# A change to a kernel

A Trainium2 kernel in raw Bass. Each change is traced through the code before it is run; then its result is given, and at the end why.

## The inputs

From the reference program:

~~~python
kernel_name = 'mk_vit_tower_d2_tok_img256_r4_cf2a62'
~~~

The reference program's inputs, by name, type and shape:

~~~text
x: float32 [4, 64, 64, 64]
L0_tok_qkv_w: float32 [192, 64]
L0_tok_qkv_b: float32 [192]
L0_tok_proj_w: float32 [64, 64]
L0_tok_proj_b: float32 [64]
L0_attn_W_qkv: float32 [192, 64]
L0_attn_W_proj: float32 [64, 64]
L0_attn_b_proj: float32 [64]
L0_attn_temperature: float32 [1]
L0_ffn_route_id: int32 [64]
L0_ffn_Wi: float32 [128, 64]
L0_ffn_bi: float32 [128]
L0_ffn_Wr: float32 [2, 16, 128, 128]
L0_ffn_br: float32 [2, 16, 128]
L0_ffn_Ws: float32 [2, 1, 128, 128]
L0_ffn_bs: float32 [2, 1, 128]
L0_ffn_Wo: float32 [64, 128]
L0_ffn_bo: float32 [64]
L1_attn_Wqkv: float32 [64, 192]
L1_attn_bqkv: float32 [192]
L1_ffn_weight: float32 [1, 8, 64, 64]
L1_ffn_proj_w: float32 [8, 64]
L1_ffn_proj_b: float32 [8]
L1_ffn_scale: float32 [1, 1, 64]
~~~

## The kernel

This version passes the check below. Parts that the changes do not touch are left out, as marked.

~~~python
from contextlib import ExitStack
import numpy as np
import concourse.bass as bass
from concourse import mybir
F32 = mybir.dt.float32
BF16 = mybir.dt.bfloat16
I32 = mybir.dt.int32
ALU = mybir.AluOpType
ACT = mybir.ActivationFunctionType
AX = mybir.AxisListType
P = 128
B, H, W, C = 4, 64, 64, 64
NH, HD = 8, 8
TOK = B * H * W
TILES = TOK // P
WIN = 8
QP = 4
NQ = QP * QP
HALF = 3
KS = QP + 2 * HALF
NKL = KS * KS
NKT = WIN * WIN
NC = W // QP
GUARD = 16
EDGES = GUARD + HALF * W
# ... lines 26 to 32 left out
NG = 8
# ... lines 34 to 44 left out
def shape_tables():
# ... lines 46 to 48 left out
    half = HD // 2
# ... lines 50 to 59 left out
    own = (np.arange(P)[:, None] == np.arange(P)[None, :] + 2 * HD) & (use < 2)[None, :]
# ... lines 61 to 80 left out
    t["edge"] = np.tile(edge.reshape(STRIPS, 2, 8, NKL)[:, :, :, order].reshape(STRIPS, 2, 8 * NKL), (B, 1, 1))
    far = np.abs(np.arange(KS)[:, None] - HALF - np.arange(QP)[None, :]) > HALF
    mask = np.zeros((2, C, NH, QP, QP), np.float32)
# ... lines 84 to 87 left out
    mask = mask.reshape(P, P)
    t["m_init"], t["q_rows"] = np.ascontiguousarray(mask.T), -mask
    i = np.arange(P, dtype=np.float64)
    t["decay"] = np.where(i[None, :] >= i[:, None], ALPHA ** -(i[:, None] + 1), 0.0).astype(np.float32)
# ... lines 92 to 102 stand in the diff
    t["decay_k"] = (ALPHA ** (P - 1 - i))[:, None].astype(np.float32)
    return t
def build(nc, a, out):
    ctx = ExitStack()
    with ctx:
        def sb(name, shape, dt=F32):
            return ctx.enter_context(nc.sbuf_tensor(name, shape, dt))
        def sem(name):
            return ctx.enter_context(nc.semaphore(name))
        bank = {n: ctx.enter_context(nc.psum_tensor("ps_" + n, [P, 512], F32)) for n in ("T", "J1", "AV", "OT")}
# ... lines 113 to 127 left out
        w_i, b_i = sb("w_i", [P, HID]), sb("b_i", [P, 1])
        experts = sb("experts", [P, NLAY, NEXP + 1, HID + 1])
        shared = sb("shared", [P, NLAY, HID + 1])
# ... lines 131 to 137 stand in the diff
        route_i, route_f, route_ok, route_x = sb("route_i", [1, 64], I32), sb("route_f", [1, 64]), sb("route_ok", [1, 64]), sb("route_x", [1, 64], I32)
        minus_half = sb("minus_half", [P, 4])
        zeros = sb("zeros", [C, 4 * C])
        xT = sb("xT", [P, 2, 512])
        t_cos, t_sin, rot = sb("t_cos", [P, 512]), sb("t_sin", [P, 512]), sb("rot", [P, 2, 512])
        prob1, rec1, aT1 = sb("prob1", [P, 4, 512]), sb("rec1", [P, 256]), sb("aT1", [P, 512])
        top1, top1_T = sb("top1", [P, 4, 32]), sb("top1_T", [P, P], BF16)
        tile_a, tile_b = sb("tile_a", [P, 2, 1024]), sb("tile_b", [P, 2, 1024])
        q_block, v_patch = tile_a, tile_b[0:NKL, :, :].rearrange("k a (p c) -> k a p c", c=C)
        key_st, key_patch, key_rows = sb("key_st", [P, KS * W + 8]), sb("key_patch", [P, 2, 8 * NKL]), sb("key_rows", [P, 2, 8 * NKL])
# ... lines 148 to 151 left out
        xn, minus_mean, shift = sb("xn", [P, 2, C]), sb("minus_mean", [P, 2]), sb("shift_pre", [P, 2])
        xnp = sb("xnp", [P, 2, 256])
        kpad, q_sb, v_sb = sb("kpad", [C, 2, QP * W]), sb("q_sb", [P, 2, 256]), sb("v_sb", [P, 2, 2, C])
        xfgT, xrT = sb("xfgT", [P, 256]), sb("xrT", [P, 256])
        ln_sb = {}
        for n, t in (("pre", 2), ("ffn", 2), ("ret", 2), ("bin", 2)):
            ln_sb[n] = (sb("stats_" + n, [P, t, 6]), sb("mv_" + n, [P, t, 2]), sb("veps_" + n, [P, t]), sb("rstd_" + n, [P, t]))
        xn_fg, xn_r = sb("xn_fg", [P, 2, P]), sb("xn_r", [P, 2, P])
        keep = sb("keep", [P, 2, NSTRIP])
        hidT = sb("hidT", [P, 3, 256])
        w_exp = sb("w_exp", [P, NLAY, HID + 1])
        ud3, kd3, v3, sd3 = sb("ud3", [P, 256]), sb("kd3", [P, 2, P]), sb("v3", [P, 2, C]), sb("sd3", [P, 2, P])
        state = sb("state", [P, 4, C])
        xs = sb("xs", [P, 256], BF16)
# ... lines 166 to 178 stand in the diff
        s_shared = sem("shared_expert_made")
        s_qk = sem("query_key_product")
        s_const = sem("constants_made")
# ... lines 182 to 184 left out
        s_placed = sem("gate_weights_placed")
        s_gate_w = sem("gate_weights_in")
        s_clear = sem("gate_rows_cleared")
        s_bias = sem("window_bias")
        def named(prefix, *names):
            return {n: sem(prefix + "_" + n) for n in names}
        def times(count, most=None):
            if isinstance(count, int):
                return max(min(count, most) if most else count, 0) + 1
            return count + 1
        s_settled = sem("settled")
        def settle(eng):
            eng.sem_inc(s_settled, 1)
        T1 = named("tok", "x_in0", "x_in1", "qk_ps", "rope_mul", "rope", "k_ps", "k_sb", "v_ps", "v_sb", "max_ps", "max_done", "top_ps", "top_sb",
                   "scores", "exp_done", "av_done", "rec_done", "attn_out", "proj", "h_done")
        T2 = named("loc", "q_in", "k_in", "edge_in0", "edge_in1", "v_in0", "v_in1", "q_block", "k_patch", "max_ps", "max_done", "maxT", "negmax",
                   "scores", "exp_done", "av_done", "rec_done", "attn_out", "proj", "h_done")
        L = named("pre", "stats", "mv", "veps", "rstd", "minus_mean", "shift", "xn", "xT_ps", "xT_sb", "kq_ps", "v_ps", "k_sb", "q_sb", "v_sb", "stored0", "stored1",
# ... lines 203 to 209 stand in the diff
            return count + 1 + CREDIT
        s_tok = [bank["S0"], bank["S1"], bank["J2"], bank["MX"]]
        k_tok = [tile_a[:, par, :].rearrange("k (w n) -> k w n", w=WIN) for par in range(2)]
        v_tok = [tile_b[:, par, :].rearrange("k (p s h e) -> k p s h e", p=4, s=2, h=4) for par in range(2)]
# ... lines 214 to 216 left out
        def rows_of(x):
            return slice(C * x, C * (x + 1))
# ... lines 219 to 221 left out
        def inside(i):
            return i if not isinstance(i, int) or 0 <= i < NSTRIP else None
# ... lines 224 to 253 left out
        def pairs(eng, part, end=1):
# ... lines 255 to 268 left out
        def value_rows(i, group):
            first, n = ((0, QP), (1, 3), (NC - 1, 3))[group]
            src = v_d[bass.ds(i * (QP * W) + GUARD + first, NC), :]
            return bass.AP(src.tensor, src.offset, [[W * C, KS], [NC * C, n], [1, NC * C]])
        def value_keys(par, group):
            at, n = ((0, QP), (QP * KS, 3), (7 * KS, 3))[group]
            return v_patch[at:at + KS * n, par, :, :].rearrange("k a c -> k (a c)")
        block = ctx.enter_context(nc.Block())
        @block.sync
        def _(sp):
# ... lines 279 to 281 left out
            later = [(q_mask[:, :], a["q_mask"]), (ones_h[:, :, :], a["ones_h"]), (q_rows[:, :], a["q_rows"]), (m_sb[:, :], a["m_init"]),
                     (decay[:, :], a["decay"]), (decay_q[:, :], a["decay_q"]), (key_rows[:, 0, :], a["key_rows"]),
                     (key_rows[:, 1, :], a["key_rows"]), (decay_k[:, :], a["decay_k"]), (w_kq2[:, :], a["w_kq2"]), (w_v2[:, :], a["w_v2"]),
# ... lines 285 to 291 stand in the diff
            def x_in(i, par):
                sp.wait_ge(T1["v_ps"], times(i - 1))
                sp.dma_start(xT[:, par, :], a["x"][bass.ds(i, 1), :, :].rearrange("a r n -> (a r) n")).then_inc(T1["x_in%d" % par], 16)
            for signal in T1.values():
                sp.sem_inc(signal, 1)
            x_in(0, 0)
            for dst, src in loads:
                sp.dma_start(dst, src).then_inc(s_w, 16)
            for n, (dst, src) in enumerate(later):
                sp.dma_start(dst, src).then_inc(s_later, 16)
                if n % 8 == 7 and n < 24:
                    x_in(n // 8 + 1, (n // 8 + 1) % 2)
            with sp.Fori(2, NT // 2) as j:
                x_in(j * 2, 0)
                x_in(j * 2 + 1, 1)
            sp.wait_ge(s_const, NCONST)
            for at in (0, FLAT - EDGES):
                sp.dma_start(k_d[:, at:at + EDGES], zeros[:, 0:EDGES]).then_inc(L["padded"], 16)
                sp.dma_start(v_d[at:at + EDGES, :].rearrange("n c -> (n c)").rearrange("(p n) -> p n", p=C), zeros[:, 0:EDGES]).then_inc(L["padded"], 16)
            def store_rows(m, par):
                at = bass.ds(m * (QP * W) + EDGES, QP * W)
                sp.wait_ge(L["k_sb"], times(m + 1))
                settle(sp)
                sp.dma_start(k_d[:, at], kpad[:, par, :]).then_inc(L["stored%d" % par], 16)
                sp.wait_ge(L["q_sb"], times(m + 1))
                settle(sp)
                sp.dma_start(q_d[bass.ds(m, 1), :, :].rearrange("t (x c) n -> c (t x) n", c=C),
                             q_sb[C:P, par, :].rearrange("c (a n) -> c a n", n=P)).then_inc(L["stored%d" % par], 16)
                sp.wait_ge(L["v_sb"], times(m + 1))
                settle(sp)
                sp.dma_start(v_d[at, :].rearrange("(p t) c -> p (t c)", t=2), v_sb[:, par, :, :].rearrange("p t c -> p (t c)")).then_inc(L["stored%d" % par], 16)
            def stored(pair, par):
                sp.wait_ge(L["stored%d" % par], times((pair + 1) * 48))
            def keys_in(i):
# ... lines 326 to 331 left out
                sp.dma_start(q_st[:, :], q_d[bass.ds(i, 1), :, :].rearrange("a r n -> (a r) n")).then_inc(T2["q_in"], 16)
            def edge_in(i, par):
                sp.wait_ge(T2["scores"], credited((i - 1) * 2))
                settle(sp)
                sp.dma_start(key_rows[EDGE[0]:C + EDGE[1] + 1, par, :], a["edge"][bass.ds(i, 1), :, :].rearrange("a x n -> (a x) n")).then_inc(T2["edge_in%d" % par], 16)
# ... lines 337 to 357 left out
            def weights_in(i):
                sp.wait_ge(FF["hid_sb"], times(i * 3))
                settle(sp)
                e = sp.value_load(route_x[0:1, bass.ds(i, 1)], min_val=0, max_val=NEXP)
                sp.dma_start(w_exp[:, :, :], experts[:, :, bass.ds(e, 1), :].rearrange("p l a n -> p l (a n)")).then_inc(FF["w_in"], 16)
            def store(i):
                sp.wait_ge(BN["y"], times(i + 1))
                settle(sp)
# ... lines 366 to 375 stand in the diff
                p, g = inside(j - 7), inside(j - 4)
                if p is not None:
                    store(p)
                if g is not None:
# ... lines 380 to 385 stand in the diff
        def _(gp):
            fills = [(tile_b[:, :, :], 0.0), (top1[:, :, :], 0.0), (ones_32[:, :, :], 0.0),
                     (ones_32[0:C, 0, 0:HD], 1.0), (ones_32[0:C, 1, HD:2 * HD], 1.0), (ones_32[C:P, 0, 2 * HD:3 * HD], 1.0),
                     (ones_32[C:P, 1, 3 * HD:4 * HD], 1.0), (experts[:, :, NEXP:NEXP + 1, :], 0.0), (xnp[:, :, :], 0.0), (xn_fg[:, :, :], 0.0),
                     (xn_r[:, :, :], 0.0), (xn_r[:, :, C:C + 1], 1.0), (kd3[:, :, :], 0.0), (minus_half[:, :], -0.5), (zeros[:, :], 0.0),
                     (kpad[:, :, :], 0.0), (state[:, :, :], 0.0), (w_parts[:, :, :, :, :], 0.0)]
# ... lines 392 to 395 left out
            for n, (dst, value) in enumerate(fills):
                if n:
                    gp.wait_ge(s_const, n)
                gp.memset(dst, value).then_inc(s_const, 1)
            gp.wait_ge(s_const, NCONST)
            def tok_turned(i, par):
# ... lines 402 to 404 left out
                gp.tensor_tensor(rot[:, par, :], t_cos[:, :], t_sin[:, :], ALU.add).then_inc(T1["rope"], 1)
# ... lines 406 to 408 left out
            gp.tensor_tensor(shared[:, :, 0:HID], shared[:, :, 0:HID],
                             ident[:, :].rearrange("p (a n) -> p a n", a=1).broadcast_to((P, NLAY, P)), ALU.add).then_inc(s_shared, 1)
            gp.wait_ge(s_shared, 1)
            for l in range(NLAY):
# ... lines 413 to 415 left out
                gp.tensor_tensor(experts[:, l, :, :], experts[:, l, :, :],
                                 shared[:, l, :].rearrange("p (a n) -> p a n", a=1).broadcast_to((P, NEXP + 1, HID + 1)), ALU.add).then_inc(s_prep, 1)
# ... lines 418 to 426 left out
            def inv_std(name, q, i):
                _, _, veps, rstd = ln_sb[name]
                gp.wait_ge(q["veps"], times(i + 1))
                gp.tensor_tensor(rstd[:, :], veps[:, :], minus_half[:, 0:veps.shape[1]], ALU.pow).then_inc(q["rstd"], 1)
            def pre_std(m):
                gp.wait_ge(L["xn"], times(m * 2))
                inv_std("pre", L, m)
                _, _, _, rstd = ln_sb["pre"]
# ... lines 435 to 441 left out
            def bias_rows(m):
                gp.wait_ge(L["xn"], times((m + 1) * 2))
                settle(gp)
                gp.tensor_tensor(h[:, bass.ds(m * 2, 2), :], h[:, bass.ds(m * 2, 2), :],
                                 bias2[:, :].rearrange("p (a c) -> p a c", a=1).broadcast_to((P, 2, C)), ALU.add).then_inc(L["biased"], 1)
            def strip_patches(i, par):
# ... lines 448 to 450 left out
                gp.tensor_tensor(q_block[:, par, :].rearrange("c (p h q) -> c p h q", h=NH, q=NQ),
                                 q_st[:, :].rearrange("c (p a q) -> c p a q", a=1, q=NQ).broadcast_to((P, 8, NH, NQ)),
                                 q_mask[:, :].rearrange("c (a h e) -> c a h e", a=1, e=1).broadcast_to((P, 8, NH, NQ)),
                                 ALU.mult).then_inc(T2["q_block"], 1)
# ... lines 455 to 466 left out
            def strip(j, par):
# ... lines 468 to 473 left out
                    strip_patches(i + 2, par)
                if not isinstance(m, int) or m < NS:
# ... lines 476 to 485 stand in the diff
                    inv_std("bin", BN, b)
                if e is not None:
                    inv_std("ffn", FF, e)
                    gp.wait_ge(FF["xn"], times((e + 1) * 2))
                    settle(gp)
                    gp.tensor_tensor(h[:, bass.ds(e * 2, 2), :], h[:, bass.ds(e * 2, 2), :],
                                     b_o[:, :].rearrange("p (a c) -> p a c", a=1).broadcast_to((P, 2, C)), ALU.add).then_inc(FF["biased"], 1)
# ... lines 493 to 496 left out
        def _(pe):
# ... lines 498 to 504 left out
            pe.matmul(bank["AV"][:, 0:C], b_v1[:, :], w_p1[:, :], start=True, stop=True).then_inc(s_bias, 1)
            pe.wait_ge(s_bias, 2)
            def tok_qk(i, pair, par):
                pe.wait_ge(T1["x_in%d" % par], times((pair + 1) * 16))
# ... lines 509 to 513 left out
            def tok_keys(i, par):
                pe.wait_ge(T1["rope"], times(i + 1))
                settle(pe)
                for half, name in enumerate(("T", "J1")):
                    at = slice(256 * half, 256 * (half + 1))
                    pe.matmul(bank[name][:, at], key_shift[:, :], rot[:, par, at], start=True, stop=True).then_inc(T1["k_ps"], 1)
            def tok_v(i, par):
# ... lines 521 to 523 left out
                for p in range(4):
                    for ab in range(2):
                        for e in range(2):
                            at = 256 + (p * 2 + ab) * 32
# ... lines 528 to 547 left out
            def tok_scores(i, par):
                pe.wait_ge(T1["top_sb"], times(i + 1))
                settle(pe)
                for p in range(4):
# ... lines 552 to 554 left out
                    for ab in range(2):
                        at = slice((p * 2 + ab) * NKT, (p * 2 + ab + 1) * NKT)
# ... lines 557 to 560 left out
            def tok_values(i, par):
# ... lines 562 to 569 left out
                for p in range(4):
                    for ab in range(2):
                        for j in range(4):
                            at = slice((p * 2 + ab) * NKT, (p * 2 + ab + 1) * NKT)
# ... lines 574 to 576 left out
            def tok_project(i):
# ... lines 578 to 581 left out
                for y in range(4):
                    for y2 in range(2):
                        for ab in range(2):
                            at = 32 * (2 * y2 + ab)
# ... lines 586 to 636 left out
            def peak(j, par, g):
# ... lines 638 to 647 left out
                for u in range(4):
                    for x in range(2):
                        at = 4 * g + u
# ... lines 651 to 658 left out
            def scores(j, par, g):
# ... lines 660 to 664 left out
                for u in range(4):
                    for x in range(2):
                        at = 4 * g + u
                        pe.matmul(s_loc[x][0:NKL, u * P:(u + 1) * P], top_half(key_rows[rows_of(x), par, at * NKL:(at + 1) * NKL]), mT[rows_of(x), par, :],
                                  start=True, stop=False)
                    for x in range(2):
                        at = 4 * g + u
# ... lines 672 to 674 left out
            def values(j, par, g):
# ... lines 676 to 684 left out
                for hd in range(4):
                    for x in range(2):
                        for e in range(2):
                            m = slice(32 * (2 * x + e), 32 * (2 * x + e + 1))
                            at = prob1[0:NKL, 2 * g + x, :].rearrange("k (p h r c) -> k h p r c", p=4, h=NH, r=QP)[:, 4 * e + hd, :, :, :]
                            pe.matmul(sums[m, 4 * g:4 * g + 4, :, :], ones_h[0:NKL, hd, :], at, start=hd == 0, stop=hd == 3)
                for u in range(4):
                    for x in range(2):
                        for e in range(2):
                            m = slice(32 * (2 * x + e), 32 * (2 * x + e + 1))
                            at = prob1[0:NKL, 2 * g + x, u * P + C * e:u * P + C * (e + 1)].rearrange("k (a r c) -> k a r c", a=4, r=QP)
                            mm = pe.matmul(attn[m, 4 * g + u, :, :, :], v_patch[:, par, 8 * x + 4 * g + u, 32 * e:32 * (e + 1)], at, start=True, stop=True)
                mm.then_inc(T2["av_done"], 1)
            def project(i, taken):
# ... lines 699 to 703 left out
                for t in range(2):
                    for a4 in range(4):
                        for r in (2 * t, 2 * t + 1):
                            for x in range(2):
                                at = C * (r % 2) + 32 * x
# ... lines 709 to 743 left out
            pe.matmul(bank["AV"][:, C:C + P], w_qT[:, :], w_kT[:, :], start=True, stop=True).then_inc(s_qk, 1)
            def strips(j, par):
                f, r, g, n, q, p = (inside(j - k) for k in (1, 2, 4, 5, 6, 7))
                turns = min(max(j, 0), NSTRIP + 3) if isinstance(j, int) else j
# ... lines 748 to 757 stand in the diff
                        pe.wait_ge(BN["clip"], times(q + 1))
                    else:
                        pe.wait_ge(BN["sign"], times(q * 7 + (k if k else 1)))
                def reduce(q, pair):
                    if pair == 0:
                        signed(q, 0)
# ... lines 764 to 772 stand in the diff
                        pe.wait_ge(BN["xg"], times(2))
                    else:
                        signed(q - 1, 7)
# ... lines 776 to 778 left out
                if f is not None or g is not None:
                    if f is not None:
                        pe.wait_ge(FF["xn"], times((f + 1) * 2))
                    if g is not None:
                        pe.wait_ge(BN["xn"], times((g + 1) * 2))
                        pe.wait_ge(BN["gates"], times(g))
                    if p is not None:
                        pe.wait_ge(BN["ys"], times(p))
# ... lines 787 to 797 left out
                if f is not None or g is not None:
# ... lines 799 to 801 left out
                    if g is not None:
                        pe.wait_ge(BN["xs"], times(g + 1))
# ... lines 804 to 806 left out
                    if g is not None:
                        pe.matmul(bank["T"][:, 0:256], w_gate[C:P, :], xfgT[C:P, :], start=True, stop=True).then_inc(BN["g_ps"], 1)
                if q is not None:
                    pe.wait_ge(BN["ysum"], times(q))
                    reduce(q, 0)
                if r is not None:
                    pe.wait_ge(RT["xn"], times((r + 1) * 2))
# ... lines 814 to 835 left out
                if p is not None:
                    pe.wait_ge(BN["ysum"], times(p + 1))
                    pe.wait_ge(BN["ys"], times(p))
                    pe.wait_ge(FF["xT_sb"], times(turns))
                    if g is not None:
# ... lines 841 to 847 stand in the diff
                    weights(5, par, unit(5, par))
                    reduce(q, 1)
                if f is not None:
# ... lines 851 to 853 left out
                if g is not None:
                    if q is not None:
                        signed(q, 4)
                    pe.wait_ge(BN["xs"], times(g + 1))
                    if isinstance(g, int) and g == 0:
                        pe.wait_ge(s_placed, 3)
# ... lines 860 to 862 left out
                    mm.then_inc(BN["x_ps"], 1)
# ... lines 864 to 883 left out
                if g is not None:
                    pe.wait_ge(BN["xg"], times(g + 1))
# ... lines 886 to 892 left out
                        pe.matmul(bank["OT"][:, 256 + t * C:256 + (t + 1) * C], sd3[:, t, :], v3[:, t, :], start=True, stop=False)
                        mm = pe.matmul(bank["OT"][:, 256 + t * C:256 + (t + 1) * C], ud3[:, t * P:(t + 1) * P], state[:, 2 * par + t, :], start=False, stop=True)
                    mm.then_inc(RT["out_ps"], 1)
# ... lines 896 to 903 stand in the diff
                    weights(0, 1 - par, ring(8, par))
            staggered(pe, strips)
        @block.scalar
        def _(act):
# ... lines 908 to 910 left out
            def tok_v(i, par):
                act.wait_ge(T1["v_ps"], times(i + 1))
                act.wait_ge(T1["av_done"], times(i - 1))
                for ab in range(2):
                    for e in range(2):
                        at = HD * (2 * e + ab)
                        act.activation(v_tok[par][rows_of(e), :, ab, :, at:at + HD],
                                       bank["OT"][rows_of(e), 256:512].rearrange("k (p s h d) -> k p s h d", p=4, s=2, d=HD)[:, :, ab, :, :], ACT.Copy).then_inc(T1["v_sb"], 1)
            def tok(j, par):
# ... lines 920 to 922 left out
                act.activation(top1_T[:, :], s_tok[3][:, 0:P], ACT.Copy, scale=-1.0).then_inc(T1["top_sb"], 1)
# ... lines 924 to 934 left out
            def pre_norm(m):
                _, mv, _, rstd = ln_sb["pre"]
# ... lines 937 to 1008 left out
            def strips(j, par):
                f, r, g, q, p = (inside(j - k) for k in (1, 2, 4, 6, 7))
                def sign(k):
                    act.wait_ge(BN["w_ps"], times(q * 8 + k + 1))
                    act.wait_ge(BN["y_part"], times(q * 4 + k // 2 - 1))
                    act.activation(sgn[:, k % 4, :], unit(k, par)[:, :], ACT.Sign).then_inc(BN["sign"], 1)
                if q is not None:
                    sign(0)
# ... lines 1017 to 1023 stand in the diff
                if g is not None:
                    act.wait_ge(BN["x_ps"], times(g))
                    act.activation(xs[:, :], bank["T"][:, 0:256], ACT.Sign).then_inc(BN["xs"], 1)
                if q is not None:
                    sign(2)
# ... lines 1029 to 1031 left out
                if r is not None:
                    act.wait_ge(RT["xT_ps"], times(r + 1))
                    act.activation(xrT[:, :], bank["OT"][:, 0:256], ACT.Copy).then_inc(RT["xT_sb"], 1)
                if q is not None:
                    sign(3)
# ... lines 1037 to 1041 left out
                if r is not None:
                    act.wait_ge(RT["ud"], times(r + 1))
                    act.activation(v3[:, :, :], bank["OT"][:, 256:384].rearrange("p (t c) -> p t c", t=2), ACT.Copy).then_inc(RT["v"], 1)
# ... lines 1045 to 1054 left out
        def _(dve):
            def moments(name, q, i, src):
                stats, mv, veps, _ = ln_sb[name]
# ... lines 1058 to 1065 left out
                dve.tensor_scalar(veps[:, :], mv[:, :, 1], EPS, None, ALU.add).then_inc(q["veps"], 1)
            def normalize(name, q, i, src, dst, turned, count):
                _, mv, _, rstd = ln_sb[name]
# ... lines 1069 to 1075 left out
                    dve.tensor_scalar(d, s, mv[:, t, 0:1], rstd[:, t:t + 1], ALU.subtract, ALU.mult).then_inc(q["xn"], 1)
# ... lines 1077 to 1083 left out
            dve.tensor_copy(bias1[:, :], bank["AV"][:, 0:C]).then_inc(s_bias, 1)
# ... lines 1085 to 1099 left out
                dve.scalar_tensor_tensor(out=t_cos[:, :], in0=bank["T"][:, :], scalar=b_qk[:, 0:1], in1=cos[:, :], op0=ALU.add, op1=ALU.mult).then_inc(T1["rope_mul"], 1)
# ... lines 1101 to 1169 left out
                dve.tensor_tensor(aT1[:, :].rearrange("m (a n) -> m a n", a=4), bank["AV"][:, :].rearrange("m (a n) -> m a n", a=4),
                                  rec2[:, :].rearrange("m (a n) -> m a n", a=1).broadcast_to((P, 4, P)), ALU.mult).then_inc(T2["attn_out"], 1)
# ... lines 1172 to 1204 left out
            def add_rows(i, ps, q):
                dve.tensor_tensor(rows(i * 2, 2), bank[ps][:, 0:128].rearrange("p (t c) -> p t c", t=2), rows(i * 2, 2), ALU.add).then_inc(q["h_done"], 1)
            def gate_weights(j):
                if j == 0:
                    dve.tensor_copy(spread[:, :], spread_f[:, :]).then_inc(s_placed, 1)
                    dve.tensor_copy(lane_sum[:, 0, :], lane_sum_f[:, :]).then_inc(s_placed, 1)
                    dve.tensor_scalar(lane_sum[:, 1, :], lane_sum_f[:, :], 1.0 / TINY, None, ALU.mult).then_inc(s_placed, 1)
                    dve.tensor_copy(half_sum[:, :], half_sum_f[:, :]).then_inc(s_qk, 1)
                    dve.wait_ge(s_qk, 2)
                    dve.tensor_copy(w_qk3[:, :], bank["AV"][:, C:C + P]).then_inc(s_qk, 1)
                    dve.wait_ge(s_gate_w, 16)
                    dve.tensor_copy(w_high, w_bin).then_inc(s_placed, 1)
                    dve.wait_ge(s_placed, 4)
                    dve.tensor_tensor(w_rest, w_bin, w_high, ALU.subtract).then_inc(s_placed, 1)
# ... lines 1219 to 1235 stand in the diff
                if q is not None:
                    dve.wait_ge(BN["w_ps"], times(q * 8 + 2))
                    dve.wait_ge(BN["y_part"], times(q * 4 - 1))
                    dve.tensor_scalar(sgn[:, 1, :], unit(1, par)[:, :], -TINY, TINY, ALU.max, ALU.min).then_inc(BN["clip"], 1)
                if r is not None:
                    normalize("ret", RT, r, row(r * 2), lambda t: xn_r[:, t, 0:C], RT["xT_ps"], r)
                    dve.wait_ge(RT["s_ps"], times(r))
                    dve.wait_ge(RT["xn"], times((r + 1) * 2))
                    dve.tensor_scalar(kd3[:, 0, 0:C + 1], xn_r[:, 0, 0:C + 1], decay_k[:, :], None, ALU.mult).then_inc(RT["kd"], 1)
                    dve.tensor_scalar(kd3[:, 1, 0:C + 1], xn_r[:, 1, 0:C + 1], decay_k[:, :], keep[:, 0, bass.ds(r, 1)], ALU.mult, ALU.mult).then_inc(RT["kd"], 1)
                if b is not None:
                    dve.wait_ge(RT["out_ps"], times(b + 1))
                    dve.tensor_tensor(rows(b * 2, 2), bank["OT"][:, 256:384].rearrange("p (t c) -> p t c", t=2), rows(b * 2, 2), ALU.add).then_inc(RT["h_done"], 1)
                if g is not None:
                    dve.wait_ge(BN["g_ps"], times(g + 1))
                    dve.wait_ge(BN["xg"], times(g))
                    dve.tensor_scalar(gates[:, :], bank["T"][:, 0:256], b_gate[:, 0:1], 0.0, ALU.add, ALU.is_gt).then_inc(BN["gates"], 1)
# ... lines 1253 to 1258 left out
                if r is not None:
                    dve.wait_ge(RT["uv_ps"], times(r + 1))
                    dve.tensor_tensor(ud3[:, :], bank["OT"][:, 0:256], decay_q[:, :], ALU.mult).then_inc(RT["ud"], 1)
                if p is not None:
                    dve.wait_ge(BN["y_ps"], times(p + 1))
                    dve.wait_ge(BN["y"], times(p))
                    dve.tensor_tensor(ys[:, :, :], bank["T"][:, 256:256 + 2 * C].rearrange("p (t c) -> p t c", t=2),
                                      scale_bc[:, :].rearrange("p (a c) -> p a c", a=1).broadcast_to((P, 2, C)), ALU.mult).then_inc(BN["ys"], 1)
                if e is not None:
                    normalize("ffn", FF, e, row(e * 2), lambda t: xn_fg[:, t, 0:C], FF["xT_ps"], turns)
                if b is not None:
                    normalize("bin", BN, b, row(b * 2), lambda t: xn_fg[:, t, C:P], FF["xT_ps"], turns)
# ... lines 1271 to 1277 stand in the diff
                    dve.wait_ge(BN["ys"], times(p + 1))
                    dve.wait_ge(BN["stored"], times(p * 16))
                    dve.tensor_tensor(yo[:, :, :], ys[:, :, :], rows(p * 2, 2), ALU.add).then_inc(BN["y"], 1)
                if r is not None:
                    dve.wait_ge(RT["s_ps"], times(r + 1))
                    dve.wait_ge(RT["state"], times(r * 2))
                    dve.scalar_tensor_tensor(out=state[:, 2 * par + 1, :], in0=state[:, 2 * par, :], scalar=float(ALPHA ** P),
                                             in1=bank["OT"][:, 384:384 + C], op0=ALU.mult, op1=ALU.add).then_inc(RT["state"], 1)
                    dve.tensor_tensor(sd3[:, :, :], bank["OT"][:, 0:256].rearrange("p (t n) -> p t n", t=2),
                                      decay[:, :].rearrange("p (a n) -> p a n", a=1).broadcast_to((P, 2, P)), ALU.mult).then_inc(RT["sd"], 1)
                    dve.wait_ge(RT["state"], times(r * 2 + 1))
                    settle(dve)
                    dve.scalar_tensor_tensor(out=state[:, (2 * par + 2) % 4, :], in0=state[:, 2 * par + 1, :], scalar=keep[:, 1, bass.ds(r, 1)],
                                             in1=bank["OT"][:, 384 + C:512], op0=ALU.mult, op1=ALU.add).then_inc(RT["state"], 1)
                if f is not None:
# ... lines 1293 to 1295 left out
                    dve.tensor_tensor(rows(f * 2, 2), bank["J1"][:, 0:128].rearrange("p (t c) -> p t c", t=2), rows(f * 2, 2), ALU.add).then_inc(FF["h_done"], 1)
# ... lines 1297 to 1303 left out
NSTRIP = TOK // 256
# ... lines 1305 to 1307 left out
def kernel(x, L0_tok_qkv_w, L0_tok_qkv_b, L0_tok_proj_w, L0_tok_proj_b, L0_attn_W_qkv, L0_attn_W_proj, L0_attn_b_proj,
# ... lines 1309 to 1313 left out
    arr = {k: v for k, v in shape_tables().items()}
    arr["x"] = np.tile(n(x).reshape(TOK // 512, WIN, W // WIN, WIN, C).transpose(0, 4, 2, 1, 3).reshape(TOK // 512, C, WIN * W), (1, 2, 1))
# ... lines 1316 to 1320 left out
    arr["w_v1"] = np.tile(w[2 * C:].T, (2, 1))
# ... lines 1322 to 1328 left out
    arr["w_kq2"], arr["w_v2"] = np.concatenate([w[C:2 * C], w[:C]]).T, w[2 * C:].T
    part = (np.arange(C) // HD % 4)[:, None, None] == np.arange(4)[None, :, None]
    arr["w_p2"] = np.tile(np.where(part, n(L0_attn_W_proj).T[:, None, :], np.float32(0.0)), (2, 1, 1))
    arr["b_p2"] = n(L0_attn_b_proj).reshape(1, C)
    arr["temp"] = n(L0_attn_temperature).reshape(1, 1)
    arr["w_i"], arr["b_i"] = n(L0_ffn_Wi).T, n(L0_ffn_bi).reshape(HID, 1)
    wr, br, ws, bs = n(L0_ffn_Wr), n(L0_ffn_br), n(L0_ffn_Ws), n(L0_ffn_bs)
    arr["experts"] = np.concatenate([wr.transpose(3, 0, 1, 2), br.transpose(2, 0, 1)[..., None]], 3)
    arr["shared"] = np.concatenate([ws[:, 0].transpose(2, 0, 1), bs[:, 0].T[..., None]], 2)
    arr["w_o"], arr["b_o"] = n(L0_ffn_Wo).T, n(L0_ffn_bo).reshape(1, C)
    arr["route"] = n(L0_ffn_route_id).reshape(1, -1)
    w, b = n(L1_attn_Wqkv), n(L1_attn_bqkv)
    arr["w_qT"], arr["w_kT"] = (np.pad(_with_bias(w[:, at:at + C], b[at:at + C]).T, ((0, 0), (0, P - C - 1))) for at in (0, C))
# ... lines 1342 to 1348 stand in the diff
    for k in ("w_p1", "b_v1", "w_kq2", "w_v2", "w_i", "w_qT", "w_kT", "w_v3"):
        arr[k] = np.pad(arr[k], ((0, P - arr[k].shape[0]), (0, 0)))
    for k, v in arr.items():
        v = np.ascontiguousarray(v)
        arrays["in_" + k] = v
        aps[k] = nc.dram_tensor("in_" + k, v.shape, mybir.dt.from_np(v.dtype), kind="ExternalInput").ap()
    o = nc.dram_tensor("out_0", (B, H * W, C), F32, kind="ExternalOutput").ap()
    build(nc, aps, o)
    return _run(nc, [arrays], core_ids=[0]).results[0]["out_0"]
~~~

## The check

Each version is built for the chip and then run in the instruction-level simulator with its race detector on. The run must end, and the outputs must be finite and agree with the reference within bounds. A version can fail by a data race, a semaphore race, a deadlock, NaN or inf, wrong values, a read of memory that it has not written, or a refusal by the build. The simulator fills memory that was never written with NaN and refuses most reads of bytes that still belong to an earlier tile.

## Change 1, to the kernel above

~~~diff
--- before.py
+++ after.py
@@ -92,11 +92,11 @@
     t["decay_q"] = np.tile((ALPHA ** (i + 1) / np.sqrt(C))[None, :], (P, 2)).astype(np.float32)
     keep = (np.arange(TOK // 256) % STRIPS != STRIPS - 1).astype(np.float32)
     t["keep"] = np.repeat(np.stack([keep, keep * np.float32(ALPHA ** P)])[None], P, 0)
-    group, lane, gate = np.arange(P) // 32, np.arange(P) % 32 // NG, np.arange(P) % NG
-    t["lane_mask"] = (lane[:, None] == np.arange(4)[None, :]).astype(np.float32)
+    half, part, lane = np.arange(P) // 64, np.arange(P) % 64 // 16, np.arange(P) % 16 // NG
+    t["part_mask"] = ((part[:, None, None] == np.arange(3)[None, :, None]) & (lane[:, None, None] == np.arange(2)[None, None, :])).astype(np.float32).reshape(P, 6)
     spread = np.zeros((P, 4, P), np.float32)
     for n in range(4):
-        spread[C + 16 * n + 4 * group + lane, n, np.arange(P)] = 1
+        spread[C + 32 * half + 2 * (4 * part + n) + lane, n, np.arange(P)] = 1
     t["spread"] = spread.reshape(P, 4 * P)
     t["half_sum"] = (np.arange(P)[:, None] % C == np.arange(C)[None, :]).astype(np.float32)
     t["lane_sum"] = (np.arange(P)[:, None] % 32 == np.arange(32)[None, :]).astype(np.float32)
@@ -131,7 +131,7 @@
         w_o, b_o = sb("w_o", [P, C]), sb("b_o", [P, C])
         w_qT, w_kT, w_qk3, w_v3 = sb("w_qT", [P, P]), sb("w_kT", [P, P]), sb("w_qk3", [P, P]), sb("w_v3", [P, C])
         w_gate, b_gate = sb("w_gate", [P, P]), sb("b_gate", [P, 1])
-        w_parts, lane_mask = sb("w_parts", [P, 16, 2, 4, 32], BF16), sb("lane_mask", [P, 4])
+        w_parts, part_mask = sb("w_parts", [P, 16, 2, 2, 32], BF16), sb("part_mask", [P, 6])
         spread_f, spread = sb("spread_f", [P, 4 * P]), sb("spread", [P, 4 * P], BF16)
         lane_sum_f, lane_sum = sb("lane_sum_f", [P, 32]), sb("lane_sum", [P, 2, 32], BF16)
         half_sum_f, half_sum, scale_bc = sb("half_sum_f", [P, C]), sb("half_sum", [P, C], BF16), sb("scale_bc", [P, C])
@@ -166,13 +166,13 @@
         gates, xg = sb("gates", [P, 256]), sb("xg", [P, 1024], BF16)
         sgn = prob1[:, :, :].bitcast(BF16)
         x_parts = [tile_a[:, :, :].rearrange("p a n -> p (a n)").bitcast(BF16), tile_b[:, :, :].rearrange("p a n -> p (a n)").bitcast(BF16)]
-        PARTS = 96
-        w_bin, w_rest = key_patch[0:PARTS, :, :].rearrange("p a n -> p (a n)")[:, 0:1024], key_rows[0:PARTS, :, :].rearrange("p a n -> p (a n)")[:, 0:1024]
-        w_high, w_mid, w_sel = rot[0:PARTS, 0, :].bitcast(BF16), rot[0:PARTS, 1, :].bitcast(BF16), q_sb[0:PARTS, :, :].rearrange("p a n -> p (a n)").bitcast(BF16)
-        ysum, ys, yo = sb("ysum", [P, 256], BF16), sb("ys", [P, 2, C]), sb("yo", [P, 2, C])
+        w_bin, w_rest = key_patch[:, :, :].rearrange("p a n -> p (a n)")[:, 0:1024], key_rows[:, :, :].rearrange("p a n -> p (a n)")[:, 0:1024]
+        w_high, w_mid, w_low = rot[:, 0, :].bitcast(BF16), rot[:, 1, :].bitcast(BF16), q_sb[:, :, :].rearrange("p a n -> p (a n)").bitcast(BF16)
+        ysum, ys, yo = sb("ysum", [P, 512], BF16), sb("ys", [P, 2, C]), sb("yo", [P, 2, C])
         k_d = nc.dram_tensor("k_d", (C, FLAT), F32, kind="Internal").ap()
         v_d = nc.dram_tensor("v_d", (FLAT, C), F32, kind="Internal").ap()
         q_d = nc.dram_tensor("q_d", (NSTRIP, P, P), F32, kind="Internal").ap()
+        x_d = nc.dram_tensor("x_d", (NSTRIP, 2, 16, 4, 1024), BF16, kind="Internal").ap()
         o_v = out.rearrange("b (t p) c -> p (b t) c", p=P)
         s_w = sem("weights_loaded")
         s_later = sem("later_weights_loaded")
@@ -203,7 +203,7 @@
                   "padded", "biased")
         FF = named("ffn", "stats", "mv", "veps", "rstd", "xn", "xT_ps", "xT_sb", "w_in", "hid_ps", "hid_sb", "biased", "out_ps", "h_done")
         RT = named("ret", "stats", "mv", "veps", "rstd", "xn", "xT_ps", "xT_sb", "uv_ps", "ud", "v", "kd", "s_ps", "sd", "state", "out_ps", "h_done")
-        BN = named("bin", "stats", "mv", "veps", "rstd", "xn", "xs", "g_ps", "gates", "x_ps", "xg", "x_in", "w_ps", "sign", "clip",
+        BN = named("bin", "stats", "mv", "veps", "rstd", "xn", "xs", "g_ps", "gates", "x_ps", "xg", "x_out", "x_in0", "x_in1", "w_ps", "sign", "clip",
                    "y_part", "ysum", "y_ps", "ys", "y", "stored")
         CREDIT = 4
         def credited(count):
@@ -285,7 +285,7 @@
                      (w_p2[:, :, :], a["w_p2"]), (bias2[:, :], a["b_p2"].broadcast_to((P, C))), (temp[:, :], a["temp"].broadcast_to((P, 1))),
                      (w_i[:, :], a["w_i"]), (b_i[:, :], a["b_i"]), (shared[:, :, :], a["shared"]), (w_o[:, :], a["w_o"]),
                      (b_o[:, :], a["b_o"].broadcast_to((P, C))), (w_qT[:, :], a["w_qT"]), (w_kT[:, :], a["w_kT"]), (w_v3[:, :], a["w_v3"]),
-                     (w_gate[:, :], a["w_gate"]), (b_gate[:, :], a["b_gate"]), (lane_mask[:, :], a["lane_mask"]), (spread_f[:, :], a["spread"]),
+                     (w_gate[:, :], a["w_gate"]), (b_gate[:, :], a["b_gate"]), (part_mask[:, :], a["part_mask"]), (spread_f[:, :], a["spread"]),
                      (lane_sum_f[:, :], a["lane_sum"]), (half_sum_f[:, :], a["half_sum"]), (scale_bc[:, :], a["scale"].broadcast_to((P, C))), (route_i[:, :], a["route"]), (keep[:, :, :], a["keep"]),
                      (experts[:, :, 0:NEXP, :], a["experts"])]
             assert len(loads) == NFIRST and len(later) == NLATER
@@ -366,10 +366,15 @@
                 sp.dma_start(o_v[:, bass.ds(i * 2, 2), :], yo[:, :, :]).then_inc(BN["stored"], 16)
             def spread_in(g, par):
                 sp.wait_ge(BN["xg"], times(g + 1))
+                for half in range(2):
+                    sp.dma_start(x_d[bass.ds(g, 1), half, :, :, :].rearrange("a l g n -> g (a l) n"), xg[rows_of(half), :]).then_inc(BN["x_out"], 16)
                 sp.wait_ge(BN["w_ps"], times((g - 1) * 8))
-                for part in range(3):
-                    for n in range(4):
-                        sp.dma_start(x_parts[par][32 * part:32 * (part + 1), 1024 * n:1024 * (n + 1)], xg[32 * n:32 * (n + 1), :]).then_inc(BN["x_in"], 16)
+                sp.wait_ge(BN["x_out"], times((g + 1) * 32))
+                settle(sp)
+                for half in range(2):
+                    src = x_d[bass.ds(g, 1), half, :, :, :].rearrange("a l g n -> (a l) (g n)")
+                    src = bass.AP(src.tensor, src.offset, [[0, 3], [4096, 16], [1, 4096]])
+                    sp.dma_start(x_parts[par][C * half:C * half + 48, :], src).then_inc(BN["x_in%d" % par], 16)
             def strips(j, par):
                 if not isinstance(j, int) or j < NS:
                     weights_in(j)
@@ -380,6 +385,7 @@
                     spread_in(g, par)
             sp.wait_ge(T2["h_done"], times(NS))
             sp.dma_start(w_bin, a["w_bin"]).then_inc(s_gate_w, 16)
+            sp.wait_ge(s_clear, 4)
             staggered(sp, strips)
             sp.wait_ge(BN["stored"], times(16 * NS))
         @block.gpsimd
@@ -476,10 +482,11 @@
                     bias_rows(m)
             strips_ahead(gp, front, strip)
             gp.wait_ge(T2["h_done"], times(NS))
-            gp.memset(tile_a[PARTS:P, :, :], 0.0).then_inc(s_clear, 1)
-            gp.wait_ge(s_clear, 1)
-            gp.memset(tile_b[PARTS:P, :, :], 0.0).then_inc(s_clear, 1)
-            gp.wait_ge(s_clear, 2)
+            for n, (tile, at) in enumerate(((tile_a, 32), (tile_a, 96), (tile_b, 32), (tile_b, 96))):
+                if n:
+                    gp.wait_ge(s_clear, n)
+                gp.memset(tile[at:at + 32, :, :], 0.0).then_inc(s_clear, 1)
+            gp.wait_ge(s_clear, 4)
             def strips(j, par):
                 e, f, b = (inside(j - k) for k in (0, 1, 3))
                 if b is not None:
@@ -748,10 +755,12 @@
                 def weights(k, half, d):
                     settle(pe)
                     for oh in range(2):
-                        for a in range(2):
-                            at = (2 * (k % 2) + a) * 4 + k // 2
-                            mm = pe.matmul(d[:, a * 512 + oh * 256:a * 512 + (oh + 1) * 256], w_parts[:, at, oh, :, :].rearrange("r i o -> r (i o)"),
-                                           x_parts[half][:, at * 256:(at + 1) * 256], start=True, stop=True)
+                        for lanes in range(2):
+                            for x in range(2):
+                                at = 2 * k + lanes
+                                mm = pe.matmul(d[rows_of(lanes), x * 512 + oh * 256:x * 512 + (oh + 1) * 256],
+                                               w_parts[rows_of(x), at, oh, :, :].rearrange("r i o -> r (i o)"),
+                                               x_parts[half][rows_of(x), at * 256:(at + 1) * 256], start=True, stop=True)
                     mm.then_inc(BN["w_ps"], 1)
                 def signed(q, k):
                     if k == 1:
@@ -764,9 +773,10 @@
                     signed(q, 2 * pair + 1)
                     settle(pe)
                     for k in (2 * pair, 2 * pair + 1):
-                        for cg in range(4):
-                            mm = pe.matmul(bank["AV"][32 * cg:32 * (cg + 1), 0:256], lane_sum[:, int(k == 1), :], sgn[:, k % 4, cg * 256:(cg + 1) * 256],
-                                           start=k == 0, stop=k == 7)
+                        for oh in range(2):
+                            cg = 2 * (k % 2) + oh
+                            mm = pe.matmul(bank["AV"][32 * cg:32 * (cg + 1), :].rearrange("o (x t) -> o x t", x=2), lane_sum[:, int(k == 1), :],
+                                           sgn[:, k % 4, :].rearrange("r (x h t) -> r h x t", x=2, h=2)[:, oh, :, :], start=k < 2, stop=k >= 6)
                     mm.then_inc(BN["y_part"], 1)
                 if q is not None:
                     if isinstance(q, int) and q == 0:
@@ -841,7 +851,9 @@
                         pe.wait_ge(BN["gates"], times(g + 1))
                     settle(pe)
                     for t in range(2):
-                        mm = pe.matmul(bank["T"][:, 256 + t * C:256 + (t + 1) * C], ysum[:, t * P:(t + 1) * P], half_sum[:, :], start=True, stop=True)
+                        for x in range(2):
+                            mm = pe.matmul(bank["T"][:, 256 + t * C:256 + (t + 1) * C], ysum[:, 256 * x + t * P:256 * x + (t + 1) * P], half_sum[:, :],
+                                           start=x == 0, stop=x == 1)
                     mm.then_inc(BN["y_ps"], 1)
                 if q is not None:
                     signed(q, 3)
@@ -896,8 +908,8 @@
                 if n is not None:
                     if isinstance(n, int) and n == 0:
                         pe.wait_ge(s_placed, 13)
-                        pe.wait_ge(s_clear, 2)
-                    pe.wait_ge(BN["x_in"], times((n + 1) * 192))
+                        pe.wait_ge(s_clear, 4)
+                    pe.wait_ge(BN["x_in%d" % (1 - par)], times((n + 1 + par) * 16))
                 if q is not None:
                     signed(q, 6)
                 if n is not None:
@@ -1017,7 +1029,7 @@
                 if p is not None:
                     act.wait_ge(BN["y_part"], times(p * 4 + 4))
                     act.wait_ge(BN["y_ps"], times(p))
-                    act.activation(ysum[:, :], bank["AV"][:, 0:256], ACT.Copy).then_inc(BN["ysum"], 1)
+                    act.activation(ysum[:, :], bank["AV"][:, :], ACT.Copy).then_inc(BN["ysum"], 1)
                 if f is not None or g is not None:
                     act.wait_ge(FF["xT_ps"], times(j))
                     act.activation(xfgT[:, :], bank["T"][:, 0:256], ACT.Copy).then_inc(FF["xT_sb"], 1)
@@ -1219,17 +1231,18 @@
                 if j == 1:
                     dve.wait_ge(s_placed, 5)
                     dve.tensor_copy(w_mid, w_rest).then_inc(s_placed, 1)
-                    dve.tensor_copy(w_sel[0:32, :], w_high[0:32, :]).then_inc(s_placed, 1)
-                if j == 2:
-                    dve.wait_ge(s_placed, 7)
-                    dve.tensor_tensor(w_sel[64:96, :], w_rest[64:96, :], w_mid[64:96, :], ALU.subtract).then_inc(s_placed, 1)
-                    dve.tensor_copy(w_sel[32:64, :], w_mid[32:64, :]).then_inc(s_placed, 1)
-                if j == 3:
-                    dve.wait_ge(s_placed, 9)
-                if j in (3, 4):
-                    for lane in (2 * j - 6, 2 * j - 5):
-                        dve.tensor_scalar(w_parts[0:PARTS, :, :, lane, :], w_sel.rearrange("p (n h o) -> p n h o", n=16, h=2),
-                                          lane_mask[0:PARTS, lane:lane + 1], None, ALU.mult).then_inc(s_placed, 1)
+                    dve.wait_ge(s_placed, 6)
+                    dve.tensor_tensor(w_low, w_rest, w_mid, ALU.subtract).then_inc(s_placed, 1)
+                if j in (2, 3, 4):
+                    for lane in range(2):
+                        dve.wait_ge(s_placed, 7 + 2 * (j - 2) + lane)
+                        dst = w_parts[:, :, :, lane, :]
+                        src = (w_high, w_mid, w_low)[j - 2].rearrange("p (n h o) -> p n h o", n=16, h=2)
+                        own = part_mask[:, 2 * (j - 2) + lane:2 * (j - 2) + lane + 1]
+                        if j == 2:
+                            dve.tensor_scalar(dst, src, own, None, ALU.mult).then_inc(s_placed, 1)
+                        else:
+                            dve.scalar_tensor_tensor(out=dst, in0=src, scalar=own, in1=dst, op0=ALU.mult, op1=ALU.add).then_inc(s_placed, 1)
             def strips(j, par):
                 e, f, r, b, g, q, p = (inside(j - k) for k in (0, 1, 2, 3, 4, 6, 7))
                 turns = min(max(j, 0), NSTRIP + 3) if isinstance(j, int) else j
@@ -1271,7 +1284,7 @@
                 if g is not None:
                     dve.wait_ge(BN["x_ps"], times(g + 1))
                     dve.wait_ge(BN["gates"], times(g + 1))
-                    dve.wait_ge(BN["x_in"], times(g * 192))
+                    dve.wait_ge(BN["x_out"], times(g * 32))
                     dve.tensor_tensor(xg[:, :].rearrange("r (n t) -> r n t", n=4), ring(5, par)[:, :].rearrange("r (n t) -> r n t", n=4),
                                       gates[:, :].rearrange("r (a t) -> r a t", a=1).broadcast_to((P, 4, 256)), ALU.mult).then_inc(BN["xg"], 1)
                 if p is not None:
@@ -1342,7 +1355,7 @@
     arr["w_v3"] = _with_bias(w[:, 2 * C:], b[2 * C:])
     arr["w_gate"] = np.pad(np.tile(n(L1_ffn_proj_w).T, (1, P // NG)), ((C, 0), (0, 0)))
     arr["b_gate"] = np.tile(n(L1_ffn_proj_b), P // NG).reshape(P, 1)
-    arr["w_bin"] = np.tile(n(L1_ffn_weight)[0].reshape(NG, 4, 4, 4, C).transpose(3, 0, 2, 1, 4).reshape(32, -1), (3, 1))
+    arr["w_bin"] = np.repeat(n(L1_ffn_weight)[0].reshape(NG, 2, 16, 2, C).transpose(1, 3, 0, 2, 4).reshape(2, 1, 16, -1), 4, 1).reshape(P, -1)
     arr["scale"] = n(L1_ffn_scale).reshape(1, C)
     nc = _bacc.Bacc("TRN2", target_bir_lowering=False, num_devices=1)
     arrays, aps = {}, {}
~~~

### Trace

1. The hunks in order:
   - `shape_tables`: new `part_mask` (P, 6) and a new `spread` index.
   - `w_parts` shrinks to [P,16,2,2,32].
   - `w_bin`, `w_rest`, `w_high`, `w_mid`, `w_low` take all 128 partitions, `ysum` grows to 512 columns, and DRAM `x_d` is new.
   - Semaphores `x_out`, `x_in0`, `x_in1` replace `x_in`.
   - `later` loads `part_mask`.
   - `spread_in` goes through DRAM, and sync waits on `s_clear`.
   - gpsimd makes four clears.
   - PE: `weights`, `reduce`, the `y_ps` matmuls and the `x_in` wait change.
   - ACT copies the whole of bank AV.
   - DVE builds `w_parts` anew, and its wait before `xg` changes.
   - Host: new `w_bin` layout.

2. Does the channel order agree end to end? For column p, `spread` picks channel 32*half + 2*(4*part+n) + lane, at most row 64+32+30+1 = 127. So `xg[p, n]` holds that channel under gate p%8. The store views `x_d` as (g, l, n) = [4,16,1024], against 64 rows 16*part + l. The load reads (g n), so column 256*(4*part+n)+t. With at = 4*part+n, row l of half x holds channel 32x + 2*at + lane. Host `w_bin` reshapes to (gate, half, at, lane, o) and transposes to (half, lane, gate, at, o), repeated four times: row 64*half+16*part+8*lane+gate, column 64*at+o. The two agree.

3. Are the DMA shapes and strides right? `x_d` strides are 131072, 65536, 4096, 1024, 1. The hand-built source `[[0, 3], [4096, 16], [1, 4096]]` repeats 16 rows three times into 48 partitions, each of 4096 bf16. `tile_a` has 2048 fp32 per partition, which is 4096 bf16. A source may repeat, per the Trainium skill's page "DMA: Bandwidth & Descriptors"; the destination names each element once. The SBUF side steps partitions only in dim 0. `value_rows` gives a source of the same three-dim form to a two-dim destination.

4. Is the DRAM round trip ordered? Each strip adds 2*16 to `x_out`, and `sp.wait_ge(BN["x_out"], times((g + 1) * 32))` takes the full total: 33 for g=0, 65 for g=1, 32*NSTRIP+1 for the last. No later store is issued before that wait, so increments of another strip cannot fill it. DVE waits `times(g * 32)` before rewriting `xg`, hence both stores of strip g-1 have read it.

5. Does the `x_in` parity work? At step j, g=j-4 has parity par and n=j-5 has parity 1-par. n=0: par=1, wait 1+(0+1+1)*16 = 33, and x_in0 gets 32 from g=0. n=1: par=0, wait 1+32 = 33 on x_in1. n=2: 65 on x_in0, after two loads. n=7: par=0, 129 on x_in1 after strips 1, 3, 5, 7. Strip g+2 is loaded only after `w_ps` reaches times((g+1)*8), by which point PE has passed its wait on strip g. One semaphore therefore never carries two strips at once, and the tile being overwritten has been read.

6. Could sync and PE now block each other? Sync's wait on `w_ps` at step j asks for all eight units of strip j-6, as before. PE at that step needs `x_in` of strip j-5, loaded one step earlier. The `x_out` wait depends only on sync's own stores. The `s_clear` wait depends on gpsimd, which first needs `T2["h_done"]`, already met by sync. No cycle.

7. Who fills rows 48..63 and 112..127 of `x_parts`? The four memsets zero 32..63 and 96..127 of both tiles, each starting on a quadrant. Loads cover 0..47 and 64..111; the overlap at 32..47 and 96..111 is ordered by `sp.wait_ge(s_clear, 4)`. PE also waits 4. Nothing read is unwritten or stale. The matching weight rows have part 3, whose mask is zero in all six columns.

8. `s_placed` counts: j=0 ends at 5, j=1 gives `w_mid` 6 and, after a wait on 6, `w_low` 7. j=2 waits 7, 8 and ends at 9; j=3 waits 9, 10; j=4 waits 11, 12, ends at 13. PE waits 13. In-place `dst` at j=3 lane 0 reads what increment 8 made, closed by the wait on 9. Mask column 2*part+lane fits the reshape. Each row gets at most one nonzero term, so the bf16 adds are exact. The `w_low` target `q_sb` has 512 fp32, 1024 bf16; `key_patch` has 1600 columns. Their earlier users end before `h_done`.

9. `weights`: lhsT is [64, 64], rhs [64, 256], output 64 partitions. Do two row tiles hit one bank? Row tile x=0 writes columns 0..511 of the unit and x=1 writes 512..1023, one bank each. The "PSUM — Partial Sum Buffer" page of the Trainium skill forbids different row tiles in one bank at once; here they are in different banks. Each matmul is a closed group, so a repeated start clears bits but not data. Channels covered: 8 units x 2 `lanes` x 2 lane x 2 x = 64. The increment sits on the last matmul, and matmuls complete in program order per "TensorE: Matmul & The Clock Gate" in the Trainium skill.

10. `reduce`: k even writes quadrants 0,1, k odd 2,3. Starts at k=0 and k=1 fall in different quadrants, so neither clears the other's bits; stops at 6 and 7. Rhs is [P,2,256], 512 columns, one bank. k=1 alone uses the 1/TINY weights, matching the clip. Per quadrant entries are sums of at most 16 terms of size at most one, comfortable in bf16.

11. Whether another user holds AV columns 256..511 in these strips cannot be read fully, since lines 864-883 are left out. The printed `AV[:, C:C+P]` product is consumed before q becomes active. The printed reuse is closed by `pe.wait_ge(BN["ysum"], times(q))`.

12. `y_ps`: for t=0, x=0 starts and x=1 adds; only then does t=1 start, clearing bits of a finished group. `half_sum` folds rows modulo 64, giving oh*32+o, and x adds the other channel half. ACT fills all 512 columns of `ysum` after four `y_part` counts, and waits for the earlier `y_ps`.

13. Space: `w_parts` falls from 8192 to 4096 bytes per partition, `ysum` gains 512, `part_mask` 8. No growth.

14. Nothing traced leaves a fault. The riskiest new access is the load of `x_d` into tiles partly cleared by gpsimd, closed by the full `x_out` total and `sp.wait_ge(s_clear, 4)`. The forecast is a pass, with some doubt left for the unprinted users of AV.

Verdict before the run: it passes the check (chance of passing: 86 in 100).

### Result

The version passed the check. It also gave the right result on a Trainium2 chip.

## Why change 1 passed

A near version failed with a semaphore race:

~~~text
SemaphoreRace: SP (I-589) increments semaphore 210:bin_x_in from 33 to 49 and is not ordered after PE (I-4886)'s wait for it >= 33, which can be met by SP (I-563) (incremented it to 17), SP (I-564) (incremented it to 33) and also by SP (I-564) (incremented it to 33) and this update: on hardware the wait may pass after either.
~~~

From that version to this one:

~~~diff
--- before.py
+++ after.py
@@ -204,5 +204,5 @@
         FF = named("ffn", "stats", "mv", "veps", "rstd", "xn", "xT_ps", "xT_sb", "w_in", "hid_ps", "hid_sb", "biased", "out_ps", "h_done")
         RT = named("ret", "stats", "mv", "veps", "rstd", "xn", "xT_ps", "xT_sb", "uv_ps", "ud", "v", "kd", "s_ps", "sd", "state", "out_ps", "h_done")
-        BN = named("bin", "stats", "mv", "veps", "rstd", "xn", "xs", "g_ps", "gates", "x_ps", "xg", "x_out", "x_in", "w_ps", "sign", "clip",
+        BN = named("bin", "stats", "mv", "veps", "rstd", "xn", "xs", "g_ps", "gates", "x_ps", "xg", "x_out", "x_in0", "x_in1", "w_ps", "sign", "clip",
                    "y_part", "ysum", "y_ps", "ys", "y", "stored")
         CREDIT = 4
@@ -375,5 +375,5 @@
                     src = x_d[bass.ds(g, 1), half, :, :, :].rearrange("a l g n -> (a l) (g n)")
                     src = bass.AP(src.tensor, src.offset, [[0, 3], [4096, 16], [1, 4096]])
-                    sp.dma_start(x_parts[par][C * half:C * half + 48, :], src).then_inc(BN["x_in"], 16)
+                    sp.dma_start(x_parts[par][C * half:C * half + 48, :], src).then_inc(BN["x_in%d" % par], 16)
             def strips(j, par):
                 if not isinstance(j, int) or j < NS:
@@ -910,5 +910,5 @@
                         pe.wait_ge(s_placed, 13)
                         pe.wait_ge(s_clear, 4)
-                    pe.wait_ge(BN["x_in"], times((n + 1) * 32))
+                    pe.wait_ge(BN["x_in%d" % (1 - par)], times((n + 1 + par) * 16))
                 if q is not None:
                     signed(q, 6)
~~~

The weakest place is the count by which PE learns that both `x_parts` loads of a strip have landed. In the kernel before the change, DVE waited `BN["x_in"]` at `times(g * 192)` before writing `xg`, so no load of the next strip could start until the earlier strip's loads were complete. Change 1 makes DVE wait on `x_out`, which only shows that the stores to DRAM ended. Sync now issues the loads of a strip with no wait that counts the loads of the strip before on `x_in`: its `w_ps` wait at `times((g - 1) * 8)` covers strips up to g-2 only.

With one `x_in`, PE waits for 33 on strip 0, while SP (I-589) may raise 33 to 49 with nothing ordering it after that wait or after the increments that the wait counts. The message names exactly this pair. The rule comes from the message, and the Trainium skill's page "DMA: Bandwidth & Descriptors" gives the chip side: increments of two DMAs in flight on one semaphore can fill each other's count.

This version counts by parity with `BN["x_in%d" % par]`, and PE waits `times((n + 1 + par) * 16)`: 33, 33, 65 for strips 0, 1, 2. Strip g+2 shares strip g's semaphore but loads only after `w_ps` reaches `times((g + 1) * 8)`, which PE produces after its wait for strip g.

The trace in hindsight. The forecast was right. Step 5 decided it: it recounted the parity waits, 33, 33, 65 and 129, and tied the reuse of a semaphore after two strips to the `w_ps` wait. Step 4 did the same for `x_out`. Neither said that the old DVE wait on `x_in` had been what kept neighbouring strips apart. Step 11 rested on left-out lines for bank AV columns 256..511, and the close of step 8 on earlier users of the reused buffers that are only partly printed. The passing check and the right result on the chip settle both doubts for this run.

To carry over. When a change replaces a wait on a load's semaphore by a wait on another DMA stage, check whether the old wait also kept two rounds of loads from sharing that count, and that each semaphore's next round starts only after the consumer has passed its wait or after the increments which that wait counts.
